# A change to a kernel

A Trainium2 kernel in raw Bass. Each change is traced through the code before it is run; then its result is given, and at the end why.

## The inputs

From the reference program:

~~~python
kernel_name = 'mk_adaln_ffn_d2_seqx_r8_36c87a'
~~~

The reference program's inputs, by name, type and shape:

~~~text
x: float32 [128, 32, 256]
itok_B_0_7: int32 [128]
L0_cond_weights: float32 [8, 32, 32]
L0_ffn_Wg: float32 [256, 4]
L0_ffn_bg: float32 [4]
L0_ffn_W1: float32 [4, 256, 1024]
L0_ffn_W2: float32 [4, 1024, 256]
L1_cond_Wg: float32 [256, 1024]
L1_cond_Wu: float32 [256, 1024]
L1_cond_Wd: float32 [1024, 256]
L1_cond_Ag: float32 [8, 256, 16]
L1_cond_Bg: float32 [8, 16, 1024]
L1_cond_Au: float32 [8, 256, 16]
L1_cond_Bu: float32 [8, 16, 1024]
L1_cond_Ad: float32 [8, 1024, 16]
L1_cond_Bd: float32 [8, 16, 256]
L1_ffn_weight: float32 [256, 256]
L1_ffn_scale_weight: float32 [256]
L1_ffn_bias: float32 [256]
~~~

## The kernel

This version passes the check below. Parts that the changes do not touch are left out, as marked.

~~~python
import concourse.bass as bass
from concourse import mybir
from contextlib import ExitStack
import numpy as np
P = 128
TOK, D, HID = 4096, 256, 1024
G = TOK // P
E, CAP = 4, 1024
EH = E // 2
Q = CAP // P
R2, Q2 = P // 2, 2 * CAP // P
KD, KH = D // P, HID // P
# ... lines 13 to 15 left out
NAD = 8
C = 2
# ... lines 18 to 52 left out
def adaln_moe_lora(nc, A, outT):
    f32, f32r, bf16 = mybir.dt.float32, mybir.dt.float32r, mybir.dt.bfloat16
    i32, u32, i16 = mybir.dt.int32, mybir.dt.uint32, mybir.dt.int16
# ... lines 56 to 61 left out
    with ctx:
# ... lines 63 to 72 left out
        def sem(name):
            return ctx.enter_context(nc.semaphore(name))
# ... lines 75 to 83 left out
        ident, iota, before, restart = vf["ident"], vf2["iota"], vf2["before"], vf2["restart"]
        cols, out_bias, gate_b, wf_scale = vf2["cols"], vf2["out_bias"], vf2["gate_b"], vf2["scale"]
# ... lines 86 to 89 left out
        iota_b, iota_q = sb("iota_b", [P, P], bf16), sb("iota_q", [P, Q2, C], bf16)
# ... lines 91 to 125 left out
        subj_block = sb("subj_block", [P, NAD, P], f32)
        z_own = sb("z_own", [P, NAD, G * E], f32)
        mix = sb("mix", [P, G, P], f32)
# ... lines 129 to 165 left out
        adapters = sb("adapters", [P, NAD, P], f32)
# ... lines 167 to 181 left out
        logit = sb("logit", [P, E, G], f32)
        top2, low2 = sb("top2", [P, 2, G], f32), sb("low2", [P, 2, G], f32)
        is_ge = [sb(f"is_ge{i}", [P, E - 1 - i, G], f32) for i in range(E - 1)]
        rank, unused = sb("rank", [P, E, G], f32), sb("unused", [P, E, G], f32)
# ... lines 186 to 197 left out
        before_b, ones_b = sb("before_b", [P, P], bf16), sb("ones_b", [P, P], bf16)
# ... lines 199 to 227 left out
        prod = [[sb(f"prod{j}_{i}", [P, BT], f32) for i in range(2)] for j in range(2)]
# ... lines 229 to 232 left out
        bank = [ctx.enter_context(nc.psum_tensor(f"bank{i}", [P, BT], f32)) for i in range(8)]
# ... lines 234 to 239 left out
        pack_in, pack2_in = sem("pack_in"), sem("pack2_in")
        xT_in = [sem(f"xT_in{i}") for i in range(len(XT_PARTS))]
        x_in = [sem(f"x_in{i}") for i in range(8)]
        fold_w_in, raw0_in, wg_in = sem("fold_w_in"), sem("raw0_in"), sem("wg_in")
# ... lines 244 to 250 stand in the diff
        logit_mm = sem("logit_mm")
        fold_in, item_mm, item_ev = sem("fold_in"), sem("item_mm"), sem("item_ev")
        ident_in = sem("ident_in")
        hi0, lo0 = sem("hi0"), sem("lo0")
        hi1, lo1 = sem("hi1"), sem("lo1")
# ... lines 256 to 262 stand in the diff
        xsT, xs_hi, xs_lo = sem("xsT"), sem("xs_hi"), sem("xs_lo")
        y_out = sem("y_out")
        nw_hi, w1_new, w2_new = sem("nw_hi"), sem("w1_new"), sem("w2_new")
        x1_in = [sem(f"x1_in{i}") for i in range(2)]
# ... lines 267 to 281 left out
        def pieces(t):
            n = max(1, 1024 // t.shape[2])
            return [slice(a, min(a + n, t.shape[1])) for a in range(0, t.shape[1], n)]
# ... lines 285 to 295 left out
        ROWS_FIRST = 12
        ROW_STEPS = [2, 2, 2, 2, 4, 2, 2, 2, 1, 1]
        assert ROWS_FIRST + sum(ROW_STEPS) == G and len(ROW_STEPS) == SEARCH_STEPS
# ... lines 299 to 301 left out
        def step0(s):
# ... lines 303 to 305 left out
            return b, s % KH, part, slice(part * n, (part + 1) * n), slice(0, n)
# ... lines 307 to 314 left out
        def last_stores(queue, side):
            t, n = NB1 - 1, SB // 4
            mine = [[(2 * j + side) * n + i for i in range(n)] for j in range(2)]
            to = [[queue.value_load(sample_at[0:1, t * SB + i:t * SB + i + 1], min_val=0, max_val=TOK // 32 - 1) for i in half]
                  for half in mine]
# ... lines 320 to 326 left out
        def _(sp):
# ... lines 328 to 346 left out
            sp.wait_ge(zeroed, 2)
# ... lines 348 to 351 left out
            for i in range(8):
                if i == ROWS_FIRST // GB:
# ... lines 354 to 356 left out
                if i == ROWS_FIRST // GB - 1:
                    sp.wait_ge(raw0_in, 16)
                    load_w2(0)
            def load1(*pairs, into):
                for tile, src in pairs:
                    sp.dma_start(tile[:, :, :], src.rearrange("(k p) n -> p k n", p=P)).then_inc(into, 16)
            def init_x1(i):
                gs = slice(i * G // 4, (i + 1) * G // 4)
# ... lines 365 to 376 left out
            load1((wu_raw, A["L1_cond_Wu"]), (a_raw[:, 0:KD, :], A["ag_all"]), (a_raw[:, KD:2 * KD, :], A["au_all"]), into=raw1_in)
# ... lines 378 to 380 left out
            load1((b_raw[:, :, 0:HID], A["bg_all"]), (b_raw[:, :, HID:2 * HID], A["bu_all"]), (a_raw[:, 2 * KD:, :], A["ad_all"]),
                  into=raw2_in)
# ... lines 383 to 391 left out
            for t in range(NB1 - 1):
                sp.wait_ge(out_ev, KD * (t + 1))
                for i in range(SB):
                    s_ = sp.value_load(sample_at[0:1, t * SB + i:t * SB + i + 1], min_val=0, max_val=TOK // 32 - 1)
                    sp.dma_start(out_v[:, :, bass.ds(s_, 1), :], out_sb[t % 2][:, :, i * 32:(i + 1) * 32].unsqueeze(2)
                                 ).then_inc(out_done[t % 2], 16)
            last_stores(sp, 0)
            sp.wait_ge(out_done[0], 16 * SB * NB1 // 2)
            sp.wait_ge(out_done[1], 16 * SB * NB1 // 2)
        @block.gpsimd
# ... lines 402 to 410 stand in the diff
                pool.wait_ge(route_out, e + 1)
                if b == 0:
                    pool.wait_ge(flat_out, 128)
# ... lines 414 to 417 left out
                for q in range(GB):
                    pool.indirect_dma_start(
                        out=xg[:, q, :], out_offset=None, in_=flat_rows[:, :],
                        in_offset=bass.IndirectOffsetOnAxis(ap=slot_row[:, e, half * GB + q:half * GB + q + 1], axis=0),
                    ).then_inc(gathered[q], 16)
            def scatter(b):
                e, half = b // 2, b % 2
                if b:
                    pool.wait_ge(scattered, 16 * GB * b)
                for q in range(GB):
                    pool.wait_ge(y_out, GB * b + q + 1)
                    pool.indirect_dma_start(
                        out=x1_rows[:, :],
                        out_offset=bass.IndirectOffsetOnAxis(ap=slot_row[:, e, half * GB + q:half * GB + q + 1], axis=0),
                        in_=y_sb[half][:, q, :], in_offset=None, compute_op=ALU.add).then_inc(scattered, 16)
# ... lines 433 to 485 left out
        def _(act):
            act.wait_ge(pack_in, 32)
            act.activation(ident_r[:, :], ident, ACT.Copy).then_inc(ident_in, 1)
            act.wait_ge(zeroed, 2)
            for j in range(4):
                r = slice(32 * j, 32 * j + 32)
                last = act.activation(subj_block[r, :, r], subj_w[r, :, :], ACT.Copy)
            last.then_inc(blocks_in, 1)
            for q in range(4):
                act.wait_ge(z_mm, q + 1)
# ... lines 496 to 501 stand in the diff
            act.wait_ge(pack2_in, 16)
            act.activation(vals[:, :, 0], cols[:, 0:1].to_broadcast([P, G]), ACT.Copy)
            act.activation(vals[:, :, 1], iota[:, 1:G + 1], ACT.Copy).then_inc(vals_in, 1)
# ... lines 505 to 510 stand in the diff
                    last = act.activation(raw_wd[:, 2 * (n - G):2 * (n - G) + 2, :],
                                          src[:, :].rearrange("p (a n) -> p a n", a=2), ACT.Copy)
                last.then_inc(item_ev, 1)
                if n < G and n % GB == GB - 1 and n >= ROWS_FIRST - 1:
                    if n == ROWS_FIRST - 1:
                        act.wait_ge(prob_in, 1)
                    for i in range(ROWS_FIRST // GB) if n == ROWS_FIRST - 1 else (n // GB,):
                        act.activation(x_sb[:, i * GB:(i + 1) * GB, D:], prob[:, :, i * GB:(i + 1) * GB].rearrange("p e g -> p g e"),
                                       ACT.Copy).then_inc(rows_in, 1)
                if n in (ROWS_FIRST + 3, ROWS_FIRST + 5):
                    k = (n - ROWS_FIRST - 3) // 2
                    if k == 0:
                        act.wait_ge(raw0_in, 16)
                    act.activation(w1[0][:, k, :], w1_raw[:, k, :], ACT.Copy).then_inc(hi0, 1)
                if n == G - 1:
                    act.wait_ge(raw0_in, 32)
                    for a in pieces(w2_raw):
                        act.activation(w2[0][:, a, :], w2_raw[:, a, :], ACT.Copy).then_inc(hi0, 1)
                    act.activation(warm[:, :], cols[:, 0:1], ACT.Gelu)
            def first_hi(c):
                act.wait_ge(xsT, c + 1)
                act.activation(xs[0][0][:, :, c * P:(c + 1) * P],
                               bank[FIRST_BANKS[c]][:, 0:KD * P].rearrange("p (k n) -> p k n", k=KD), ACT.Copy).then_inc(xs_hi, 1)
            def slots_hi(b, k, src):
                act.wait_ge(xsT, parts_before(b) + k + 1)
                act.activation(xs[b % 2][0][:, k, :], src[:, :], ACT.Copy).then_inc(xs_hi, 1)
                if k == KD - 1:
                    slot_scales(b)
            def slot_scales(b):
                act.activation(slot_p[:, b // 2, b % 2 * GB:(b % 2 + 1) * GB], xg[:, :, D + b // 2], ACT.Copy).then_inc(slot_in, 1)
            def rows_of_y(b, quarters):
# ... lines 542 to 544 left out
                for q in quarters:
                    if b == NB0 - 1 and q >= 2:
                        act.wait_ge(down0, STEPS0 - GB + q + 2)
                    elif q == 0:
                        act.wait_ge(down0, KH * (b + 2))
                    act.activation(y_sb[b % 2][:, q, :], y_at(b, q), ACT.Copy,
                                   scale=slot_p[:, e, (b % 2) * GB + q:(b % 2) * GB + q + 1]).then_inc(y_out, 1)
            def last_hi(q):
                if q >= 2:
                    act.wait_ge(down0, STEPS0 - GB + q + 2)
                elif q == 0:
                    act.wait_ge(down0, KH * (NB0 + 1))
                act.activation(y_last[0][:, q, :], y_at(NB0 - 1, q), ACT.Copy,
                               scale=slot_p[:, E - 1, GB + q:GB + q + 1]).then_inc(y_hi, 1)
            def adapter_column(t, par, i):
                at_ = act.value_load(pair_at[0:1, bass.ds(2 * t + i, 1)], min_val=0, max_val=P - RANK)
                r = slice(i * RANK, (i + 1) * RANK)
                for j in range(2):
                    act.activation(a_pair[par][:, 0:KD, 2 * j:2 * j + 2, r],
                                   a_all[j][:, 0:2 * KD, bass.ds(at_, RANK)].bitcast(f32).rearrange("p (i k) r -> p k i r", i=2),
                                   ACT.Copy)
                return act.activation(ad_pair[par][:, :, r], a_raw[:, 2 * KD:, bass.ds(at_, RANK)], ACT.Copy)
            act.wait_ge(item_mm, ITEMS)
            act.activation(raw_bd[:, 0, :], bank[(ITEMS - 1) % 4][:, 0:D], ACT.Copy).then_inc(item_ev, 1)
            first_hi(0)
            first_hi(1)
            for s in range(STEPS0):
                b, h, part, _, n = step0(s)
# ... lines 573 to 583 left out
                if s in SPLIT_STEPS:
# ... lines 585 to 591 left out
                    act.activation(SPLITS1[i][1], SPLITS1[i][0], ACT.Copy).then_inc(hi1, 1)
# ... lines 593 to 606 left out
                if b % 2 and b < NB0 - 1:
# ... lines 608 to 610 left out
                    act.activation(w1[0][:, :, hc], w1_raw[:, :, hc], ACT.Copy).then_inc(nw_hi, 1)
                    if h >= 2:
                        act.wait_ge(down0, s - 1)
                        act.activation(w2[0][:, h - 2, :], w2_raw[:, h - 2, :], ACT.Copy).then_inc(nw_hi, 1)
                if b and b % 2 == 0 and h < 2:
                    act.wait_ge(down0, s - 1)
                    act.activation(w2[0][:, KH - 2 + h, :], w2_raw[:, KH - 2 + h, :], ACT.Copy).then_inc(nw_hi, 1)
# ... lines 618 to 626 left out
            def x1_parts(par, n, k):
                act.wait_ge(x1_t, n)
                act.activation(x1T[par][:, k, :], bank[7][:, :], ACT.Copy)
                act.activation(x1s[par][0][:, k, :], bank[7][:, :], ACT.Copy).then_inc(x1_act, 1)
            def first_u():
                act.wait_ge(u_ev, 1)
                act.activation(ug[0][0:32, :], um[0:32, :], ACT.Copy).then_inc(u_hi, 1)
                act.activation(uu[0][32:64, :], um[32:64, :], ACT.Copy).then_inc(uu_hi, 1)
                act.activation(uu[0][96:128, :], um[96:128, :], ACT.Copy).then_inc(u_rows, 1)
            def u_copies(t, par):
                act.wait_ge(u_ev, t + 1)
                for j, u in enumerate((ug[par], uu[par])):
                    act.activation(u[32 * j:32 * j + 32, :], um[32 * j:32 * j + 32, :], ACT.Copy).then_inc(u_hi, 1)
                    act.activation(u[32 - 32 * j:64 - 32 * j, :], um[32 * j:32 * j + 32, :], ACT.Copy)
                    act.activation(u[96:128, :], um[64 + 32 * j:96 + 32 * j, :], ACT.Copy).then_inc(u_rows, 1)
# ... lines 642 to 656 left out
            for k in range(KD):
                act.wait_ge(x1_sum, k + 1)
                act.activation(x1s[0][0][:, k, :], x1T[0][:, k, :], ACT.Copy).then_inc(x1_act, 1)
# ... lines 660 to 670 left out
        def _(dve):
            n_chain = 0
            def link(ins):
                nonlocal n_chain
                n_chain += 1
                ins.then_inc(chain, 1)
                dve.wait_ge(chain, n_chain)
# ... lines 678 to 683 stand in the diff
            dve.tensor_tensor(subj_mask[:, :, :], adapter_of, over(adapter_id, G), ALU.is_equal)
            dve.tensor_tensor(subj_is[:, :, :], adapter_of, over(adapter_id, G), ALU.is_equal)
            def z_masked(q):
                dve.wait_ge(z_tr, q + 1)
                src = bank[4 + q % 2][:, 0:2 * P].rearrange("p (g r) -> p g r", r=32)[:, :, 0:E]
                dve.tensor_tensor(z_own[:, :, q * G:(q + 1) * G].rearrange("p a (g e) -> p a g e", e=E),
                                  src.unsqueeze(1).to_broadcast([P, NAD, 8, E]),
                                  over(subj_mask[:, :, q * 8:(q + 1) * 8], E), ALU.mult).then_inc(z_in, 1)
            def mix_of(a):
                link(dve.copy_predicated(mix_row[:, :, :], over(subj_is[:, a, :], 32),
                                         subj_w[:, a, :].unsqueeze(1).to_broadcast([P, G, 32])))
# ... lines 695 to 710 stand in the diff
                first_cand = dve.tensor_copy(cand[hf_][:, :, :], over(steps[:, 0, :], EH))
            def done(ins):
                nonlocal n_chain
                n_chain += 1
                ins.then_inc(chain, 1)
                return n_chain
            halves_e = [slice(0, EH), slice(EH, E)]
# ... lines 718 to 726 left out
            def met(i, hf_, summed):
                dve.wait_ge(chain, summed)
                return done(dve.scalar_tensor_tensor(step_kept(i)[:, halves_e[hf_], 0:CAND], passed_n[hf_][:, :, :], float(CAP),
                                                     cand[hf_][:, :, :].rearrange("p j e -> p e j"), ALU.is_ge, ALU.mult))
            def best(i, hf_, met_):
                dve.wait_ge(chain, met_)
# ... lines 733 to 735 left out
            def next_cand(i, hf_, best_):
                dve.wait_ge(chain, best_)
                return done(dve.tensor_tensor(cand[hf_][:, :, :],
                                              step_kept(i)[:, halves_e[hf_], CAND].unsqueeze(1).to_broadcast([P, CAND, EH]),
                                              over(steps[:, i % HIGH_STEPS, :], EH), ALU.add))
            def ask(hf_, ready):
                dve.wait_ge(chain, ready)
                dve.tensor_tensor(passed[hf_][:, :, :, :], key[hf_][:, :, :].unsqueeze(1).to_broadcast([P, CAND, G, EH]),
                                  cand[hf_][:, :, :].unsqueeze(2).to_broadcast([P, CAND, G, EH]), ALU.is_ge).then_inc(asked, 1)
            def low_keys(best_):
                for hf_ in range(2):
                    dve.wait_ge(chain, best_[hf_])
                    last = done(dve.tensor_tensor(key_f[hf_][:, 0, :, :], key[hf_][:, :, :],
                                                  found(hf_).unsqueeze(1).to_broadcast([P, G, EH]), ALU.subtract))
                for hf_ in range(2):
                    dve.wait_ge(chain, last - 1 + hf_)
                    done(dve.scalar_tensor_tensor(key_f[hf_][:, 1, :, :], key_f[hf_][:, 0, :, :], 2.0 ** LOW_BITS,
                                                  by_e(low_key[:, halves_e[hf_], :]), ALU.mult, ALU.add))
                for hf_ in range(2):
# ... lines 755 to 804 stand in the diff
            top_, mid, end, r2, r4 = p1, p2, rest_, m2, neg
            done(dve.tensor_tensor(r2[:, :], r_[:, :], r_[:, :], ALU.mult))
            done(dve.tensor_scalar(top_[:, :], r_[:, :], c7, c6, ALU.mult, ALU.add))
            done(dve.tensor_scalar(end[:, :], r_[:, :], c3, c2, ALU.mult, ALU.add))
            link(dve.tensor_scalar(mid[:, :], r_[:, :], c5, c4, ALU.mult, ALU.add))
            first = done(dve.tensor_tensor(top_[:, :], top_[:, :], r2[:, :], ALU.mult))
            second = done(dve.tensor_tensor(end[:, :], end[:, :], r2[:, :], ALU.mult))
            done(dve.tensor_tensor(r4[:, :], r2[:, :], r2[:, :], ALU.mult))
            dve.wait_ge(chain, first)
            first = done(dve.tensor_tensor(mid[:, :], mid[:, :], top_[:, :], ALU.add))
# ... lines 815 to 825 stand in the diff
            link(dve.scalar_tensor_tensor(t_eg[1][:, :, :], rank[:, :, :], 1.0,
                                          p2[:, :].unsqueeze(1).to_broadcast([P, E, G]), ALU.is_equal, ALU.mult))
            dve.tensor_tensor(prob[:, :, :], t_eg[0][:, :, :], t_eg[1][:, :, :], ALU.add).then_inc(prob_in, 1)
            dve.wait_ge(prob_in, 1)
            for hf_, es in enumerate(halves_e):
                shifted = done(dve.tensor_scalar(high_key[:, es, :].bitcast(u32), prob[:, es, :].bitcast(u32), LOW_BITS, None,
                                                 ALU.logical_shift_right))
            for hf_, es in enumerate(halves_e):
                dve.wait_ge(chain, shifted - 1 + hf_)
                keyed = done(dve.scalar_tensor_tensor(key[hf_][:, :, :], by_e(unused[:, es, :]), -100.0, by_e(high_key[:, es, :]),
                                                      ALU.mult, ALU.add))
            first, second = keyed - 1, keyed
            for i in range(SEARCH_STEPS):
                ask(0, first)
                ask(1, second)
                if i == 0:
                    done(dve.tensor_scalar(low_key[:, :, :].bitcast(u32), prob[:, :, :].bitcast(u32), 2 ** LOW_BITS - 1, None,
                                           ALU.bitwise_and))
                    done(dve.tensor_tensor(score[:, :, :], prob[:, :, :], unused[:, :, :], ALU.subtract))
# ... lines 845 to 847 left out
                if i > HIGH_STEPS:
                    n = (i - HIGH_STEPS - 1) * P
                    r = (slice(None), n // D, slice(n % D, n % D + P))
# ... lines 851 to 865 left out
            def threshold(hf_, best_):
                dve.wait_ge(chain, best_)
                es = halves_e[hf_]
                return done(dve.tensor_tensor(thr[:, es].bitcast(i32), thr_high[:, es], thr_bits[:, es], ALU.bitwise_or))
            def kinds(es):
                thr_b = over(thr[:, es], G)
# ... lines 872 to 876 left out
            first_e, later = slice(0, 1), slice(1, E)
            first = threshold(0, first)
            second = best(SEARCH_STEPS - 1, 1, second)
            dve.wait_ge(chain, first)
# ... lines 881 to 883 left out
            dve.wait_ge(chain, second)
            kinds(later)
            dve.wait_ge(ranked, 1)
            def prefixes(es):
                n = es.stop - es.start
                cs = slice(0, n * 2 * G)
# ... lines 890 to 893 left out
                dve.wait_ge(chain, i)
                done(dve.tensor_tensor(flat(prefix), flat(prefix), counts[:, 1, cs], ALU.subtract))
                dve.wait_ge(chain, scanned + 1)
# ... lines 897 to 901 left out
            def positions(es):
                dve.tensor_copy(pos_q[:, es, :, :], over(pos_i[1][:, es, :], C))
                link(dve.tensor_copy(pos_r[:, es, :, :], over(pos_i[0][:, es, :], C)))
            prefixes(first_e)
# ... lines 906 to 911 stand in the diff
                i = done(dve.tensor_tensor(onehot_q[:, g, :, :], pos_q[:, e, g, :].unsqueeze(2).to_broadcast([P, n, Q2, C]),
                                           iota_q[:, :, :].unsqueeze(1).to_broadcast([P, n, Q2, C]), ALU.is_equal))
                dve.tensor_tensor(onehot_r[:, g, :].rearrange("p g (r c) -> p g r c", c=C),
                                  pos_r[:, e, g, :].unsqueeze(2).to_broadcast([P, n, R2 // C, C]),
                                  iota_b[:, 0:R2].rearrange("p (r c) -> p r c", c=C).unsqueeze(1).to_broadcast([P, n, R2 // C, C]),
                                  ALU.is_equal)
                dve.wait_ge(chain, i)
                dve.tensor_tensor(slotted[:, g, :, :], onehot_q[:, g, :, :],
                                  vals[:, g, :].unsqueeze(2).to_broadcast([P, n, Q2, C]), ALU.mult).then_inc(route_in, 1)
            def route_read(e):
                dve.wait_ge(route_mm, e + 1)
                link(dve.tensor_copy(routed[:, :, :], bank[7][:, 0:Q * C].rearrange("p (q c) -> p q c", c=C)))
# ... lines 924 to 930 left out
            def first_lo(c):
                dve.wait_ge(xs_hi, c + 1)
                hi, lo = (t[:, :, c * P:(c + 1) * P] for t in xs[0])
                dve.tensor_tensor(lo, bank[FIRST_BANKS[c]][:, 0:KD * P].rearrange("p (k n) -> p k n", k=KD), hi.bitcast(f32),
                                  ALU.subtract).then_inc(xs_lo, 1)
            def first_w2_lo(i):
                a = pieces(w2_raw)[i]
                dve.wait_ge(hi0, KD + i + 1)
                dve.tensor_tensor(w2[1][:, a, :], w2_raw[:, a, :], w2[0][:, a, :].bitcast(f32), ALU.subtract).then_inc(lo0, 1)
            def slots_lo(b, k, src):
                dve.wait_ge(xs_hi, parts_before(b) + k + 1)
                hi, lo = xs[b % 2]
                dve.tensor_tensor(lo[:, k, :], src[:, :], hi[:, k, :].bitcast(f32), ALU.subtract).then_inc(xs_lo, 1)
            n_new = 0
            def new_lo(lo, hi, r, done):
# ... lines 946 to 948 left out
                dve.tensor_tensor(lo, r, hi.bitcast(f32), ALU.subtract).then_inc(done, 1)
            def count_adapters():
                link(dve.tensor_copy(sample_f[:, :], vi["sample"]))
                link(dve.tensor_tensor(adapters[:, :, :], sample_f[:, :].unsqueeze(1).to_broadcast([P, NAD, P]),
                                       over(adapter_id, P), ALU.is_equal))
                link(dve.tensor_reduce(left[:, 0, :], adapters[:, :, :], AX.X, ALU.add))
                link(dve.tensor_scalar(left[:, 0, :], left[:, 0, :], float(NAD), None, ALU.mult))
            def rank_samples():
                link(dve.tensor_tensor(adapters[:, 0, :], sample_f[:, :], ident, ALU.mult))
                link(dve.tensor_reduce(own_id[:, :], adapters[:, 0, :], AX.X, ALU.add))
                dve.tensor_scalar(adapter_is[:, :], adapter_id, own_id[:, :], None, ALU.is_equal)
                link(dve.scalar_tensor_tensor(adapters[:, 0, :], sample_f[:, :], own_id[:, :], before, ALU.is_equal, ALU.mult))
                link(dve.tensor_reduce(sample_rank[:, :], adapters[:, 0, :], AX.X, ALU.add))
                dve.tensor_copy(order[:, 0, :], adapter_id)
                dve.tensor_scalar(order[:, 1, :], adapter_id, -1.0, None, ALU.mult)
                link(dve.tensor_scalar(sample_rank[:, :], sample_rank[:, :], float(NAD), None, ALU.mult))
            def choose_pair(t):
                link(dve.tensor_tensor(keys[:, 0, :], order[:, 0, :], left[:, t, :], ALU.add))
                link(dve.tensor_tensor(keys[:, 1, :], order[:, 1, :], left[:, t, :], ALU.subtract))
                link(dve.tensor_reduce(ends[:, :], keys[:, :, :], AX.X, ALU.max))
                link(dve.tensor_tensor(pair_is[:, t, :, :], keys[:, :, :], over(ends[:, :], NAD), ALU.is_equal))
# ... lines 970 to 987 left out
            def sample_goes():
# ... lines 989 to 996 left out
                dve.tensor_scalar(goes_is[:, :], iota, goes_to[:, :], None, ALU.is_equal).then_inc(placed, 1)
# ... lines 998 to 1031 left out
            def last_lo(q):
                dve.wait_ge(y_hi, q + 1)
                dve.scalar_tensor_tensor(y_last[1][:, q, :], y_at(NB0 - 1, q), slot_p[:, E - 1, GB + q:GB + q + 1],
                                         y_last[0][:, q, :].bitcast(f32), ALU.mult, ALU.subtract).then_inc(y_lo, 1)
# ... lines 1036 to 1038 left out
            for k in range(KD):
                dve.wait_ge(hi0, k + 1)
                for at_ in range(0, HID, HID // 2):
                    dve.tensor_tensor(w1[1][:, k, at_:at_ + HID // 2], w1_raw[:, k, at_:at_ + HID // 2],
                                      w1[0][:, k, at_:at_ + HID // 2].bitcast(f32), ALU.subtract).then_inc(lo0, 1)
# ... lines 1044 to 1047 left out
            for s in range(STEPS0):
                b, h, part, _, n = step0(s)
                hi, lo = hid[s % 4]
                dve.wait_ge(gelu0, s + 1)
                dve.tensor_tensor(lo[:, n], hf[s % 2][:, n], hi[:, n].bitcast(f32), ALU.subtract).then_inc(hid0, 1)
# ... lines 1053 to 1068 left out
                if s in SPLIT_STEPS:
                    i = SPLIT_STEPS.index(s)
                    dve.wait_ge(hi1, i + 1)
                    dve.tensor_tensor(SPLITS1[i][2], SPLITS1[i][0], SPLITS1[i][1].bitcast(f32), ALU.subtract).then_inc(lo1, 1)
# ... lines 1073 to 1104 left out
            def x1_low(par, n, k, src):
                dve.wait_ge(x1_act, n)
                dve.tensor_tensor(x1s[par][1][:, k, :], src, x1s[par][0][:, k, :].bitcast(f32),
                                  ALU.subtract).then_inc(x1_lo, 1)
# ... lines 1109 to 1111 left out
            def first_u():
# ... lines 1113 to 1116 left out
                dve.tensor_tensor(ug[0][64:96, :], um[0:32, :], ug[0][0:32, :].bitcast(f32), ALU.subtract).then_inc(u_lo, 1)
                dve.tensor_copy(uu[0][0:32, :], um[32:64, :])
                dve.wait_ge(uu_hi, 1)
                dve.tensor_tensor(uu[0][64:96, :], um[32:64, :], uu[0][32:64, :].bitcast(f32), ALU.subtract).then_inc(uu_first, 1)
            def u_low(t, par):
                for j, u in enumerate((ug[par], uu[par])):
                    dve.wait_ge(u_hi, 2 * t + j)
                    dve.tensor_tensor(u[64:96, :], um[32 * j:32 * j + 32, :], u[32 * j:32 * j + 32, :].bitcast(f32),
                                      ALU.subtract).then_inc(u_lo, 1)
            def finish_v(t):
# ... lines 1127 to 1133 left out
                masked(vm, v_sum, t, slice(0, 32)).then_inc(v_ev, 1)
# ... lines 1135 to 1138 left out
                dve.tensor_tensor(vm_hi[32:64, :], vm[0:32, :], vm_hi[0:32, :].bitcast(f32), ALU.subtract).then_inc(v_lo, 1)
            def finish_last_v():
                dve.wait_ge(v_mm, NB1)
                for j in range(2):
# ... lines 1143 to 1147 left out
                    dve.tensor_tensor(vs[:, c], vm[:, c], vm_hi[:, c].bitcast(f32), ALU.subtract).then_inc(v_lo, 1)
# ... lines 1149 to 1163 left out
            def steps1(t, par, pair, first, last):
                for h in range(KH):
                    s = KH * t + h
                    if h == 2 and not first:
                        before_ = pair if par else pair - 1
# ... lines 1169 to 1182 left out
                    dve.tensor_tensor(hid1[h % 4][1][:, :], prod[par][h][:, :], hid1[h % 4][0][:, :].bitcast(f32),
                                      ALU.subtract).then_inc(hid1_s, 1)
# ... lines 1185 to 1213 left out
        def _(pe):
# ... lines 1215 to 1221 left out
            every = slice(None)
            pe.wait_ge(pack_in, 32)
            def z_products(i):
                part, at_ = (i // 2, i % 2 * BT) if i < 6 else (i - 3, 0)
                pe.wait_ge(xT_in[part], 16)
                for k in range(KD):
                    for j in range(GB):
                        last = pe.matmul(bank[i // 2][32 * j:32 * j + 32, i % 2 * P:(i % 2 + 1) * P], gate_w[:, k, :],
                                         xT[part][:, k, at_ + j * P:at_ + (j + 1) * P], start=k == 0, stop=k == KD - 1, tile_position=(0, 32 * j))
                if i % 2:
                    last.then_inc(z_mm, 1)
            def z_by_token(q):
                pe.wait_ge(z_ev, q + 1)
                if q >= 2:
                    pe.wait_ge(z_in, q - 1)
# ... lines 1237 to 1252 stand in the diff
                    for a in range(2):
                        fold_half(n, a)
                    return
                if n >= 4:
                    pe.wait_ge(item_ev, n - 3)
                out = bank[n % 4]
                if n < G:
                    if n % GB == 0:
                        pe.wait_ge(x_in[n // GB], 16)
                    last = pe.matmul(out[:, 0:D], mix[:, n, :], x_sb[:, n, 0:D], start=True, stop=True)
# ... lines 1263 to 1266 left out
            def fold_half(n, a):
# ... lines 1268 to 1272 left out
                for k in range(KD):
                    last = pe.matmul(bank[n % 4][:, a * D:(a + 1) * D], wdT[:, k, h * P:(h + 1) * P], wfT_s[:, k, :],
                                     start=k == 0, stop=k == KD - 1)
                if a:
# ... lines 1277 to 1282 stand in the diff
                    for at_ in range(0, G, SUMS):
                        last = pe.matmul(into[:, 0:EH * CAND * SUMS], ones_b[:, :],
                                         passed[hf_][:, :, at_:at_ + SUMS, :].rearrange("p j g e -> p j (g e)"),
                                         start=at_ == 0, stop=at_ == G - SUMS, skip_group_check=True)
# ... lines 1287 to 1292 stand in the diff
                n = (es.stop - es.start) * 2 * G
                pe.matmul(bank[5 - i][:, 0:n], before_b[:, :], marks, start=True, stop=True)
                pe.matmul(bank[5 - i][:, n:2 * n], ones_b[:, :], marks, start=True, stop=True).then_inc(ranked, 1)
            for n in range(G, G + FOLDS_FIRST):
                item(n)
            def keep_busy(n, into, parts):
                for _ in range(n):
                    pe.matmul(into[:, :], parts[0][:, 0, 0:P], parts[0][:, 0, 0:BT], start=True, stop=True)
            def route(e):
                if e:
                    pe.wait_ge(route_out, e)
                for g in range(G):
                    if g % (G // 4) == 0:
                        pe.wait_ge(route_in, 4 * e + g // (G // 4) + 1)
                    for j in range(2):
                        last = pe.matmul(bank[7][j * R2:(j + 1) * R2, 0:Q * C], onehot_r[:, g, :],
# ... lines 1309 to 1311 left out
            def slots_transposed(b, k, into):
                pe.wait_ge(xs_lo, parts_before(b) + k)
                for c in range(GB):
                    pe.wait_ge(gathered[c], 16 * (b + 1))
                    last = pe.transpose(into[:, c * P:(c + 1) * P].bitcast(f32r), xg[:, c, k * P:(k + 1) * P].bitcast(f32r), ident_r[:, :])
# ... lines 1317 to 1344 left out
            def down(s, split=False):
                b, h, part, _, n = step0(s)
# ... lines 1347 to 1624 left out
~~~

## The check

Each version is built for the chip and then run in the instruction-level simulator with its race detector on. The run must end, and the outputs must be finite and agree with the reference within bounds. A version can fail by a data race, a semaphore race, a deadlock, NaN or inf, wrong values, a read of memory that it has not written, or a refusal by the build. The simulator fills memory that was never written with NaN and refuses most reads of bytes that still belong to an earlier tile.

## Change 1, to the kernel above

~~~diff
--- before.py
+++ after.py
@@ -244,7 +244,7 @@
         raw1_in, raw2_in = sem("raw1_in"), sem("raw2_in")
         flat_out = sem("flat_out")
         x1_init, spare_out = sem("x1_init"), sem("spare_out")
-        zeroed = sem("zeroed")
+        zeroed, mix_zeroed = sem("zeroed"), sem("mix_zeroed")
         z_mm, z_ev, z_tr, z_in, blocks_in = sem("z_mm"), sem("z_ev"), sem("z_tr"), sem("z_in"), sem("blocks_in")
         mix_rows, mixed = sem("mix_rows"), sem("mixed")
         prob_in, rows_in, slot_in = sem("prob_in"), sem("rows_in"), sem("slot_in")
@@ -256,7 +256,7 @@
         chain = sem("chain")
         asked, counted = sem("asked"), [sem("counted_low"), sem("counted_high")]
         ranks_in, ranked = sem("ranks_in"), sem("ranked")
-        vals_in = sem("vals_in")
+        vals_in, casts_in = sem("vals_in"), sem("casts_in")
         route_in, route_mm, route_out = sem("route_in"), sem("route_mm"), sem("route_out")
         gathered, scattered = [sem(f"gathered{i}") for i in range(GB)], sem("scattered")
         up0, gelu0, hid0, down0 = sem("up0"), sem("gelu0"), sem("hid0"), sem("down0")
@@ -402,9 +402,11 @@
         def _(pool):
             pool.memset(zeros[:, :], 0.0).then_inc(zeroed, 1)
             pool.memset(subj_block[:, :, :], 0.0).then_inc(zeroed, 1)
-            pool.memset(mix[:, :, :], 0.0).then_inc(zeroed, 1)
+            pool.memset(mix[:, G // 2:G, :], 0.0).then_inc(zeroed, 1)
             pool.wait_ge(zeroed, 3)
+            pool.wait_ge(mix_zeroed, 1)
             pool.wait_ge(mix_rows, 1)
+            pool.wait_ge(z_in, 4)
             pool.tensor_copy(mix[96:128, :, 96:128], mix_row[96:128, :, :]).then_inc(mixed, 1)
             def gather(b):
                 e, half = b // 2, b % 2
@@ -496,6 +498,7 @@
                 act.activation(zT[:, q, :], bank[q][:, 0:2 * P], ACT.Copy).then_inc(z_ev, 1)
             act.wait_ge(mix_rows, 1)
             act.wait_ge(zeroed, 3)
+            act.wait_ge(mix_zeroed, 1)
             for j in range(3):
                 r = slice(32 * j, 32 * j + 32)
                 act.activation(mix[r, :, r], mix_row[r, :, :], ACT.Copy).then_inc(mixed, 1)
@@ -505,6 +508,10 @@
             for n in range(ITEMS - 1):
                 act.wait_ge(item_mm, n + 1)
                 src = bank[n % 4]
+                if n == ROWS_FIRST + 1:
+                    act.activation(before_b[:, :], before, ACT.Copy)
+                    act.activation(iota_b[:, :], iota, ACT.Copy)
+                    act.activation(iota_q[:, :, :], iota[:, 0:Q2].unsqueeze(2).to_broadcast([P, Q2, C]), ACT.Copy).then_inc(casts_in, 1)
                 if n < G:
                     last = act.activation(x_sb[:, n, 0:D], src[:, 0:D], ACT.Copy)
                 else:
@@ -678,6 +685,7 @@
             def over(ap, n):
                 return ap.unsqueeze(len(ap.shape)).to_broadcast(list(ap.shape) + [n])
             adapter_id = vf["adapter"]
+            dve.memset(mix[:, 0:G // 2, :], 0.0).then_inc(mix_zeroed, 1)
             dve.wait_ge(pack_in, 32)
             link(dve.tensor_copy(subj_f[:, :], vi["subj"]))
             adapter_of = subj_f[:, :].unsqueeze(1).to_broadcast([P, NAD, G])
@@ -695,16 +703,16 @@
             link(dve.tensor_copy(mix_row[:, :, :], subj_w[:, 0, :].unsqueeze(1).to_broadcast([P, G, 32])))
             for a in range(1, 5):
                 mix_of(a)
-            for q in range(3):
-                z_masked(q)
-                mix_of(5 + q)
+            z_masked(0)
+            mix_of(5)
+            z_masked(1)
+            mix_of(6)
+            z_masked(2)
+            mix_of(7)
             dve.memset(ones_b[:, :], 1.0).then_inc(mix_rows, 1)
             z_masked(3)
             dve.wait_ge(pack2_in, 16)
             dve.tensor_copy(rank[:, :, :], behind)
-            dve.tensor_copy(before_b[:, :], before)
-            dve.tensor_copy(iota_b[:, :], iota)
-            dve.tensor_copy(iota_q[:, :, :], over(iota[:, 0:Q2], C))
             dve.memset(kept[0][0][:, :, CAND], 0.0)
             dve.memset(kept[1][HIGH_STEPS % 2][:, :, CAND], 0.0)
             for hf_ in range(2):
@@ -755,50 +763,48 @@
                     dve.wait_ge(chain, last + 1 + hf_)
                     last_ = done(dve.tensor_scalar(key[hf_][:, :, :], key_f[hf_][:, 1, :, :], 0.0, 2.0 ** LOW_BITS - 1, ALU.max, ALU.min))
                 return last_ - 1, last_
-            dve.wait_ge(logit_mm, 1)
-            link(dve.tensor_tensor(logit[:, :, :].rearrange("p e g -> p g e"), bank[6][:, 0:P].rearrange("p (g e) -> p g e", e=E),
-                                   gate_b.unsqueeze(1).to_broadcast([P, G, E]), ALU.add))
+            for i in range(2):
+                g = slice(i * G // 2, (i + 1) * G // 2)
+                dve.wait_ge(logit_mm, i + 1)
+                biased = done(dve.tensor_tensor(logit[:, :, g].rearrange("p e g -> p g e"),
+                                                bank[6 + i][:, 0:P // 2].rearrange("p (g e) -> p g e", e=E),
+                                                gate_b.unsqueeze(1).to_broadcast([P, G // 2, E]), ALU.add))
+            dve.wait_ge(chain, biased)
             m1, m2, neg, n_f, n_i, r_, t_, p1, p2, rest_ = t_g
             even, odd = logit[:, 0:E:2, :], logit[:, 1:E:2, :]
             dve.tensor_tensor(top2[:, :, :], even, odd, ALU.max)
             i = done(dve.tensor_tensor(low2[:, :, :], even, odd, ALU.min))
-            for d in range(1, E):
-                ge = done(dve.tensor_tensor(is_ge[d - 1][:, :, :], logit[:, 0:E - d, :], logit[:, d:E, :], ALU.is_ge))
+            ge = []
+            def is_ge_of(d):
+                ge.append(done(dve.tensor_tensor(is_ge[d - 1][:, :, :], logit[:, 0:E - d, :], logit[:, d:E, :], ALU.is_ge)))
+            def rank_add(d, before_):
+                dve.wait_ge(chain, before_)
+                return done(dve.tensor_tensor(rank[:, d:E, :], rank[:, d:E, :], is_ge[d - 1][:, :, :], ALU.add))
+            def rank_subtract(d, before_):
+                dve.wait_ge(chain, before_)
+                return done(dve.tensor_tensor(rank[:, 0:E - d, :], rank[:, 0:E - d, :], is_ge[d - 1][:, :, :], ALU.subtract))
             dve.wait_ge(chain, i)
-            dve.tensor_tensor(m1[:, :], top2[:, 0, :], top2[:, 1, :], ALU.max)
             dve.tensor_tensor(neg[:, :], top2[:, 0, :], top2[:, 1, :], ALU.min)
             i = done(dve.tensor_tensor(rest_[:, :], low2[:, 0, :], low2[:, 1, :], ALU.max))
-            def rank_add(d):
-                return done(dve.tensor_tensor(rank[:, d:E, :], rank[:, d:E, :], is_ge[d - 1][:, :, :], ALU.add))
-            def rank_subtract(d):
-                return done(dve.tensor_tensor(rank[:, 0:E - d, :], rank[:, 0:E - d, :], is_ge[d - 1][:, :, :], ALU.subtract))
-            dve.wait_ge(chain, ge)
-            ranked_ = rank_add(1)
+            dve.tensor_tensor(m1[:, :], top2[:, 0, :], top2[:, 1, :], ALU.max)
             dve.wait_ge(chain, i)
             i = done(dve.tensor_tensor(m2[:, :], neg[:, :], rest_[:, :], ALU.max))
-            dve.wait_ge(chain, ranked_)
-            ranked_ = rank_subtract(1)
+            is_ge_of(3)
             dve.wait_ge(chain, i)
             i = done(dve.tensor_tensor(neg[:, :], m2[:, :], m1[:, :], ALU.subtract))
-            dve.wait_ge(chain, ranked_)
-            ranked_ = rank_add(2)
+            is_ge_of(2)
             dve.wait_ge(chain, i)
             i = done(dve.tensor_scalar(neg[:, :], neg[:, :], -87.0, None, ALU.max))
-            dve.wait_ge(chain, ranked_)
-            ranked_ = rank_subtract(2)
+            is_ge_of(1)
             dve.wait_ge(chain, i)
             i = done(dve.tensor_scalar(n_f[:, :], neg[:, :], LOG2E, MAGIC + 127.0, ALU.mult, ALU.add))
-            dve.wait_ge(chain, ranked_)
-            ranked_ = rank_add(3)
+            ranked_ = rank_add(3, ge[0])
             dve.wait_ge(chain, i)
             i = done(dve.tensor_scalar(p1[:, :], n_f[:, :], -(MAGIC + 127.0), None, ALU.add))
-            dve.tensor_scalar(n_i[:, :].bitcast(u32), n_f[:, :].bitcast(u32), 23, None, ALU.logical_shift_left)
-            dve.wait_ge(chain, ranked_)
-            ranked_ = rank_subtract(3)
+            ranked_ = rank_subtract(3, ranked_)
             dve.wait_ge(chain, i)
             i = done(dve.scalar_tensor_tensor(r_[:, :], p1[:, :], -LN2_HI, neg[:, :], ALU.mult, ALU.add))
-            dve.wait_ge(chain, ranked_)
-            dve.tensor_scalar(unused[:, :, :], rank[:, :, :], 2.0, None, ALU.is_ge)
+            dve.tensor_scalar(n_i[:, :].bitcast(u32), n_f[:, :].bitcast(u32), 23, None, ALU.logical_shift_left)
             dve.wait_ge(chain, i)
             link(dve.scalar_tensor_tensor(r_[:, :], p1[:, :], -LN2_LO, r_[:, :], ALU.mult, ALU.add))
             c7, c6, c5, c4, c3, c2 = EXP_C[:6]
@@ -815,11 +821,22 @@
             dve.wait_ge(chain, second)
             done(dve.tensor_tensor(end[:, :], end[:, :], r_[:, :], ALU.add))
             dve.wait_ge(chain, first)
-            link(dve.tensor_tensor(mid[:, :], mid[:, :], r4[:, :], ALU.mult))
-            link(dve.tensor_tensor(t_[:, :], mid[:, :], end[:, :], ALU.add))
-            link(dve.scalar_tensor_tensor(t_[:, :], t_[:, :], 1.0, n_i[:, :], ALU.add, ALU.mult))
-            link(dve.tensor_scalar(m1[:, :], t_[:, :], 1.0, None, ALU.add))
-            link(dve.reciprocal(p1[:, :], m1[:, :]))
+            i = done(dve.tensor_tensor(mid[:, :], mid[:, :], r4[:, :], ALU.mult))
+            ranked_ = rank_add(2, ranked_)
+            dve.wait_ge(chain, i)
+            i = done(dve.tensor_tensor(t_[:, :], mid[:, :], end[:, :], ALU.add))
+            ranked_ = rank_subtract(2, ranked_)
+            dve.wait_ge(chain, i)
+            i = done(dve.scalar_tensor_tensor(t_[:, :], t_[:, :], 1.0, n_i[:, :], ALU.add, ALU.mult))
+            ranked_ = rank_add(1, ranked_)
+            dve.wait_ge(chain, i)
+            i = done(dve.tensor_scalar(m1[:, :], t_[:, :], 1.0, None, ALU.add))
+            ranked_ = rank_subtract(1, ranked_)
+            dve.wait_ge(chain, i)
+            i = done(dve.reciprocal(p1[:, :], m1[:, :]))
+            dve.wait_ge(chain, ranked_)
+            dve.tensor_scalar(unused[:, :, :], rank[:, :, :], 2.0, None, ALU.is_ge)
+            dve.wait_ge(chain, i)
             dve.scalar_tensor_tensor(t_eg[0][:, :, :], rank[:, :, :], 0.0,
                                      p1[:, :].unsqueeze(1).to_broadcast([P, E, G]), ALU.is_equal, ALU.mult)
             link(dve.tensor_tensor(p2[:, :], t_[:, :], p1[:, :], ALU.mult))
@@ -906,6 +923,7 @@
             quarters(first_e)
             positions(first_e)
             dve.wait_ge(vals_in, 1)
+            dve.wait_ge(casts_in, 1)
             def route_make(e, part, parts=4):
                 g = slice(part * G // parts, (part + 1) * G // parts)
                 n = G // parts
@@ -1237,16 +1255,29 @@
                 for c in range(2):
                     last = pe.transpose(bank[4 + q % 2][:, c * P:(c + 1) * P], zT[:, q, c * P:(c + 1) * P], ident)
                 last.then_inc(z_tr, 1)
-            for i in range(8):
+            def idle_products(n, into):
+                for _ in range(n):
+                    pe.matmul(into[:, 0:P], ident, ident, start=True, stop=True)
+            def logits_of(half, adapters):
+                pe.wait_ge(z_in, 2 * half + 2)
+                for a in adapters:
+                    last = pe.matmul(bank[6 + half][:, 0:P // 2], subj_block[:, a, :], z_own[:, a, half * P // 2:(half + 1) * P // 2],
+                                     start=a == 0, stop=a == NAD - 1)
+                if adapters[-1] == NAD - 1:
+                    last.then_inc(logit_mm, 1)
+            idle_products(7, bank[7])
+            for i in range(7):
                 z_products(i)
                 if i in (2, 4, 6):
                     z_by_token(i // 2 - 1)
+                elif i in (1, 3):
+                    idle_products(2, bank[7])
+            pe.wait_ge(blocks_in, 1)
+            logits_of(0, range(NAD // 2))
+            z_products(7)
+            logits_of(0, range(NAD // 2, NAD))
             z_by_token(3)
-            pe.wait_ge(blocks_in, 1)
-            pe.wait_ge(z_in, 4)
-            for a in range(NAD):
-                last = pe.matmul(bank[6][:, 0:P], subj_block[:, a, :], z_own[:, a, :], start=a == 0, stop=a == NAD - 1)
-            last.then_inc(logit_mm, 1)
+            logits_of(1, range(NAD))
             pe.wait_ge(mixed, 4)
             def item(n):
                 if G <= n < ITEMS - 1:
@@ -1277,6 +1308,7 @@
                     last.then_inc(item_mm, 1)
             for n in range(ROWS_FIRST):
                 item(n)
+            idle_products(4, bank[4])
             for i in range(SEARCH_STEPS):
                 for hf_, into in enumerate((bank[7], bank[5])):
                     pe.wait_ge(asked, 2 * i + hf_ + 1)
@@ -1287,6 +1319,7 @@
                     last.then_inc(counted[hf_], 1)
                 for n in range(ROWS_FIRST + sum(ROW_STEPS[:i]), ROWS_FIRST + sum(ROW_STEPS[:i + 1])):
                     item(n)
+            pe.wait_ge(casts_in, 1)
             for i, es in enumerate((slice(0, 1), slice(1, E))):
                 pe.wait_ge(ranks_in, i + 1)
                 marks = above[:, es, :, :].rearrange("p e a g -> p (e a g)")
~~~

### Trace

1. Inventory, in diff order.
- Semaphores `mix_zeroed` and `casts_in` are new.
- Pool's memset of `mix` shrinks to g 16..31. Its copy into `mix` also waits `mix_zeroed` 1 and `z_in` 4.
- ACT waits `mix_zeroed` 1 before its `mix` copies. At n = 13 it makes `before_b`, `iota_b` and `iota_q`, which DVE made before.
- DVE zeroes `mix` g 0..15 first. The z_masked/mix_of loop is unrolled and the three casts go.
- The logit add is split over banks 6 and 7. The rank and exp chains are interleaved anew.
- DVE waits `casts_in` before `route_make`.
- PE gets idle matmuls in banks 7 and 4, logits in halves, a moved `z_products(7)`, and a `casts_in` wait before the prefix matmuls.

2. Are all bytes of `mix` zeroed before the copies land? G = 32, so DVE covers 0:16 and Pool 16:32. `zeroed` still totals 3 (zeros, subj_block, mix half), so `wait_ge(zeroed, 3)` is reachable and means all three. ACT and Pool each wait `zeroed` 3 and `mix_zeroed` 1 before writing. PE reads `mix` after `mixed` 4 = 3 from ACT + 1 from Pool, so it stands behind both memsets. `sp.wait_ge(zeroed, 2)` and ACT's first wait of 2 concern the first two Pool memsets, whose places are unchanged.

3. Does the unrolled DVE loop change anything? The old order was z_masked(q), mix_of(5 + q) for q = 0..2; the new one is identical. `mix_rows` still follows `mix_of(7)`, whose `link` waits for it.

4. PE semaphore walk.
- z_products(1), (3), (5) raise `z_mm` to 3. z_by_token(0), (1), (2) run after i = 2, 4, 6 and need `z_ev` 1, 2, 3; ACT supplies these from `z_mm` 1, 2, 3.
- `blocks_in` comes from ACT before its q loop, so the wait before z_products(7) has no link to `z_mm` 4.
- logits_of(0, 0..3) waits `z_in` 2. z_masked(1) needs `z_tr` 2, given after i = 4. Reachable.
- z_products(7) gives `z_mm` 4, ACT gives `z_ev` 4, and z_by_token(3) needs that plus `z_in` 2. Then `z_tr` 4, z_masked(3), `z_in` 4, logits_of(1).

Can Pool's new `z_in` 4 wait close a cycle? z_masked(3) depends on `z_tr` 4, which depends on ACT's q = 3 copy. That copy stands before ACT's `mix_rows` wait, and none of these depend on `mixed`. PE waits `mixed` only after logits_of(1). No cycle.

5. Half indices. `half * P // 2` gives 0:64 and 64:128 of `z_own`. z_masked(q) writes q*32:(q+1)*32, so q = 0, 1 fill the first half and q = 2, 3 the second. Needed `z_in` is 2 and 4, matching `2 * half + 2`. While PE reads columns 0:64 in each adapter row, z_masked(2) may write 64:96: disjoint bytes. DVE reads `bank[6 + i][:, 0:64]` as (g e), 16 × 4, into `logit[:, :, g]` with g 0:16 then 16:32. The shapes agree.

6. Does the interrupted accumulation in bank 6 survive? The group starts at a = 0, z_products(7) writes bank 3 columns 128:256, then a = 4..7 continue. The Trainium skill says a first matmul clears bits only in its own 2 KiB bank and quadrants, so bank 6 keeps its bits. In bank 3 the clear touches bits, not the finished columns 0:128 of z_products(6).

7. Idle matmuls. `ident` is behind `pack_in` 32. Bank 7 has no printed reader before the logits, and logits_of(1) starts with a = 0, so leftovers are overwritten. Bank 4: its last reader so far is z_masked(2), and PE has passed `z_in` 4. DVE may be reading banks 6 and 7 then, not 4. Its next printed writer is PE's own prefix at `bank[5 - 1]`. Could the search's write of bank 7 meet the DVE logit read? PE waits `asked` 1, which DVE raises long after `wait_ge(chain, biased)`. Items 0..11 use banks 0..3, which ACT finished reading at `z_ev` 4, waited by z_by_token(3). Bank 6 has no collision either: its group is complete at `logit_mm` 1, which DVE waits for before its read, and neither the idle matmuls after the logits, the items nor the search write bank 6.

8. The casts. `before` and `iota` come with pack2, and ACT waits `pack2_in` 16 before the item loop. ACT's queue is strict FIFO, and the increment sits on the last of three copies, as with `blocks_in`. Values: `iota` and `before` go to bf16 as before, by a plain Copy of the same shapes. Reachability: n = 13 needs `item_mm` 14. PE issues items 12 and 13 in search step 0, and `item_ev` 10 for item 13 is raised at n = 9. ACT at n = 11 waits `prob_in`, which DVE raises with no cast. PE's `casts_in` wait comes after all search steps. Printed readers: `before_b` in the prefix matmul behind that wait; `iota_q` and `iota_b` in `route_make` behind DVE's wait. Left-out lines could hold another reader; none is printed.

9. DVE chain, head.
- `biased` is the second add's number, so both adds are done.
- Waiting low2's number covers top2, issued before it on the same queue.
- `neg`, `rest_` (i), `m1`; wait i; m2 reads neg and rest_. Wait m2: m1, unnumbered but earlier, is done too. neg = m2 - m1 overwrites neg after m2 has read it.
- n_f follows the clamped neg; p1 waits n_f; r_ waits p1; `n_i` reads n_f, untouched since. Its consumer, the multiply into t_, comes many chain waits later.
- The second r_ step is linked, so top_ = p1 and r4 = neg are free to overwrite afterwards.

10. Ranks. `ge` = [number of d=3, d=2, d=1]. rank_add(3, ge[0]) reads is_ge[2], written by d = 3. Each later rank step waits the previous `ranked_`, which is above ge[1] and ge[2], so is_ge[1] and is_ge[0] are complete. Integer adds and subtracts commute, and all six occur: 3, 3, 2, 2, 1, 1. The initial `rank` copy stands far ahead of the first add. Slices [d:E] and [0:E-d] match is_ge's E-d rows.

11. Tail. mid * r4: r4 was issued before the `first` add that is waited. t_ = mid + end waits i; end's add precedes i. t_ · n_i, m1 and the reciprocal each wait the prior i. `unused` waits the final `ranked_`; t_eg[0] then waits the reciprocal, and rank is final. `unused` carries no number, yet the later link on p2 and `prob_in` cover it before `keyed` reads it. Is m1's reuse safe? Its old reader was neg = m2 - m1, long finished.

12. Weighing. No fault found. The riskiest new access is PE's read of `before_b`, now made by ACT in the item loop; `pe.wait_ge(casts_in, 1)` closes it. Next is the `z_own` half read, closed by `pe.wait_ge(z_in, 2 * half + 2)`. Residual doubt lies in unseen readers of the casts. The forecast is a pass.

Verdict before the run: it passes the check (chance of passing: 88 in 100).

### Result

The version passed the check. It also gave the right result on a Trainium2 chip.

## Why change 1 passed

A near version failed with a data race:

~~~text
PsumBankConflict: PSUM bank conflict (core 0): PE WRITE(bank7) and the earlier DVE READ(bank7) both use PSUM bank 7, partitions 0-31, and nothing orders them: the earlier instruction is DVE instruction #24 and engine PE is only synchronized with DVE instructions through #17.
Prior Instruction I-3939 : DVE TensorTensor wait:S[logit_mm]>=2 out=[dt.float32@logit_158_set+16:[[128, 128], [1, 16], [32, 4]]] in=[dt.float32@bank7_set:[[512, 128], [1, 64]], dt.float32@pack_f2_50_set+651:[[948, 128], [0, 16], [1, 4]]] op=AluOpType.add  update:S[chain]++1
[cut]
~~~

From that version to this one:

~~~diff
--- before.py
+++ after.py
@@ -1256,7 +1256,7 @@
                     last = pe.transpose(bank[4 + q % 2][:, c * P:(c + 1) * P], zT[:, q, c * P:(c + 1) * P], ident)
                 last.then_inc(z_tr, 1)
-            def idle_products(n):
+            def idle_products(n, into):
                 for _ in range(n):
-                    pe.matmul(bank[7][:, 0:P], ident, ident, start=True, stop=True)
+                    pe.matmul(into[:, 0:P], ident, ident, start=True, stop=True)
             def logits_of(half, adapters):
                 pe.wait_ge(z_in, 2 * half + 2)
@@ -1266,5 +1266,5 @@
                 if adapters[-1] == NAD - 1:
                     last.then_inc(logit_mm, 1)
-            idle_products(7)
+            idle_products(7, bank[7])
             for i in range(7):
                 z_products(i)
@@ -1272,5 +1272,5 @@
                     z_by_token(i // 2 - 1)
                 elif i in (1, 3):
-                    idle_products(2)
+                    idle_products(2, bank[7])
             pe.wait_ge(blocks_in, 1)
             logits_of(0, range(NAD // 2))
@@ -1309,5 +1309,5 @@
             for n in range(ROWS_FIRST):
                 item(n)
-            idle_products(4)
+            idle_products(4, bank[4])
             for i in range(SEARCH_STEPS):
                 for hf_, into in enumerate((bank[7], bank[5])):
~~~

The four added idle matmuls after items 0..11 are where this version could most easily have broken. They write PSUM just after the logits, while DVE may still be adding the bias from `bank[6 + i]`. PE's latest printed waits on DVE-driven semaphores there are `z_in` 4 and `mixed` 4. Neither follows the DVE read gated by `logit_mm` 2.

`idle_products(4, bank[4])` keeps it right. DVE's last read of bank 4 before that point is `z_masked(2)`, which gives `z_in` 3, and `logits_of(1, ...)` has already waited for 4.

The near version sent these matmuls to bank 7. The message names the `bank7` read waiting `logit_mm` >= 2, DVE #24, with PE synchronized only through #17. The printed part of the message does not name the PE write by id, but these four are the only matmuls whose bank differs between the two versions, so it is one of them. The other bank 7 idle matmuls precede the logits, and the first search matmul waits `asked` 1, which DVE raises after `dve.wait_ge(chain, biased)`.

The deciding rule comes from the message and the PSUM page of the Trainium skill: accesses by two engines to one bank and quadrant need an order. The page says the chip raises an error and readers mostly get wrong data. The near version on a chip: not run. This version passed on both.

The trace in hindsight. Step 7 decided it. It asked which banks DVE may read while the idle matmuls run ("banks 6 and 7 then, not 4") and tied bank 4 to `z_in` 4, the very point on which the near version fails. The recount agrees: `z_masked(2)` reads `bank[4 + 2 % 2]`, item 13 waits `item_ev` 10, and the six rank steps run 3, 3, 2, 2, 1, 1.



Step 12 ranked the `before_b` read as riskiest, while the near run shows bank 7 as the live hazard. Steps 7 and 8 reach only printed readers. The pass under the race detector settles the doubt about hidden readers of the three casts for the simulator, and the chip gave the right result.

To carry over. When filler matmuls are added to keep PE busy, list for their target bank the last DVE or ACT read before that point, and find the PE wait that follows that read's completion; a wait on an earlier DVE result does not cover a later read.
